# A change to a kernel

A Trainium2 kernel in Tile. Each change is traced through the code before it is run; then its result is given, and at the end why.

## The reference

~~~python
import numpy as np
import jax
import jax.numpy as jnp
def _softmax(x, axis=-1):
    return jax.nn.softmax(x, axis=axis)
def _gelu(x):
    return jax.nn.gelu(x, approximate=True)
def _silu(x):
    return jax.nn.silu(x)
def _sigmoid(x):
    return jax.nn.sigmoid(x)
def _layernorm(x, axis=-1, eps=1e-05):
    m = jnp.mean(x, axis=axis, keepdims=True)
    v = jnp.var(x, axis=axis, keepdims=True)
    return (x - m) / jnp.sqrt(v + eps)
def _scatter_add(tgt, idx, src, axis=0):
    return tgt.at[idx].add(src)
def _segment_sum(src, seg, n):
    return jax.ops.segment_sum(src, seg, n)
kernel_name = 'mk_gnn_preln_d2_gnn_r8_21e7b8'
def setup_inputs(seed: int=0):
    np.random.seed(seed)
    _w = jnp.asarray
    def _rec_inputs():
        import jax
        import jax.numpy as jnp
        _gk = jax.random.key(seed)
        x = -0.0002117 + 1 * jax.random.normal(jax.random.fold_in(_gk, 1), (12500, 256), jnp.float32)
        src = jax.random.randint(jax.random.fold_in(_gk, 2), (200000,), 0, 12500, jnp.int32)
        dst = jnp.minimum((12500 * jax.random.uniform(jax.random.fold_in(_gk, 3), (200000,)) ** 2.0).astype(jnp.int32), 99999)
        _o = jnp.argsort(dst, stable=True)
        src = src[_o]
        dst = dst[_o]
        edge_weight = jax.random.uniform(jax.random.fold_in(_gk, 13), (200000,), jnp.float32, 0.0, 1)
        edge_weight1 = jax.random.uniform(jax.random.fold_in(_gk, 14), (200000, 1), jnp.float32, 0.0, 1)
        return (x, src, dst, edge_weight, edge_weight1)
    x, src, dst, edge_weight, edge_weight1 = _rec_inputs()
    def _L0_gnn_setup():
        import jax, jax.numpy as jnp
        import numpy as np
        N_NODES = 12500
        N_EDGES = 400000
        IN_DIM = 256
        OUT_DIM = 256
        key = jax.random.key(seed)
        k1, k2, k3, k4, k5 = jax.random.split(key, 5)
        x = jax.random.normal(k1, (N_NODES, IN_DIM), dtype=jnp.float32)
        limit = np.sqrt(6.0 / (IN_DIM + OUT_DIM)).astype(np.float32)
        weight = jax.random.uniform(k2, (IN_DIM, OUT_DIM), dtype=jnp.float32, minval=-limit, maxval=limit)
        values = jax.random.uniform(k3, (N_EDGES,), dtype=jnp.float32)
        row = jnp.sort(jax.random.randint(k4, (N_EDGES,), 0, N_NODES, dtype=jnp.int32))
        col = jax.random.randint(k5, (N_EDGES,), 0, N_NODES, dtype=jnp.int32)
        return {'x': x, 'weight': weight, 'values': values, 'row': row, 'col': col}
    _L0_gnn_all = _L0_gnn_setup()
    _L0_gnn_in = {k: v for k, v in _L0_gnn_all.items() if k in ('weight',)}
    del _L0_gnn_all
    def _L1_gnn_setup():
        import jax, jax.numpy as jnp
        import numpy as np
        BS = 512
        EMBED = 256
        NHEAD = 8
        HDIM = EMBED // NHEAD
        E = BS * BS
        def _xavier(key, shape):
            lim = float(np.sqrt(6.0 / (shape[0] + shape[1])))
            return jax.random.uniform(key, shape, jnp.float32, -lim, lim)
        key = jax.random.key(seed)
        ks = jax.random.split(key, 6)
        feats = jax.random.normal(ks[0], (BS, EMBED), jnp.float32)
        dst = jnp.repeat(jnp.arange(BS), BS)
        src = jnp.tile(jnp.arange(BS), BS)
        edge_index = jnp.stack([src, dst], axis=1).astype(jnp.int32)
        edge_attr = jnp.zeros((E, 1), jnp.float32)
        return {'feats': feats, 'edge_index': edge_index, 'edge_attr': edge_attr, 'Wq': _xavier(ks[1], (EMBED, EMBED)), 'bq': jnp.zeros((EMBED,), jnp.float32), 'Wk': _xavier(ks[2], (EMBED, EMBED)), 'bk': jnp.zeros((EMBED,), jnp.float32), 'Wv': _xavier(ks[3], (EMBED, EMBED)), 'bv': jnp.zeros((EMBED,), jnp.float32), 'Wo': _xavier(ks[4], (EMBED, EMBED)), 'bo': jnp.zeros((EMBED,), jnp.float32)}
    _L1_gnn_all = _L1_gnn_setup()
    _L1_gnn_in = {k: v for k, v in _L1_gnn_all.items() if k in ('Wq', 'bq', 'Wk', 'bk', 'Wv', 'bv', 'Wo', 'bo')}
    del _L1_gnn_all
    return {'x': x, 'src': src, 'dst': dst, 'edge_weight': edge_weight, 'edge_weight1': edge_weight1, 'L0_gnn_weight': _L0_gnn_in['weight'], 'L1_gnn_Wq': _L1_gnn_in['Wq'], 'L1_gnn_bq': _L1_gnn_in['bq'], 'L1_gnn_Wk': _L1_gnn_in['Wk'], 'L1_gnn_bk': _L1_gnn_in['bk'], 'L1_gnn_Wv': _L1_gnn_in['Wv'], 'L1_gnn_bv': _L1_gnn_in['bv'], 'L1_gnn_Wo': _L1_gnn_in['Wo'], 'L1_gnn_bo': _L1_gnn_in['bo']}
def reference(x, src, dst, edge_weight, edge_weight1, L0_gnn_weight, L1_gnn_Wq, L1_gnn_bq, L1_gnn_Wk, L1_gnn_bk, L1_gnn_Wv, L1_gnn_bv, L1_gnn_Wo, L1_gnn_bo):
    import jax
    import jax.numpy as jnp
    def _L0_gnn_ref(x, weight, values, row, col):
        import jax, jax.numpy as jnp
        import numpy as np
        N_NODES = 12500
        N_EDGES = 400000
        IN_DIM = 256
        OUT_DIM = 256
        h = x @ weight
        msgs = values[:, None] * h[col]
        out = jax.ops.segment_sum(msgs, row, num_segments=N_NODES)
        return out
    def _L1_gnn_ref(feats, edge_index, edge_attr, Wq, bq, Wk, bk, Wv, bv, Wo, bo):
        import jax, jax.numpy as jnp
        import numpy as np
        BS = 512
        EMBED = 256
        NHEAD = 8
        HDIM = EMBED // NHEAD
        E = BS * BS
        def _xavier(key, shape):
            lim = float(np.sqrt(6.0 / (shape[0] + shape[1])))
            return jax.random.uniform(key, shape, jnp.float32, -lim, lim)
        bs = feats.shape[0]
        scale = 1.0 / np.sqrt(HDIM)
        q = (feats @ Wq.T + bq).reshape(bs, NHEAD, HDIM).transpose(1, 0, 2)
        k = (feats @ Wk.T + bk).reshape(bs, NHEAD, HDIM).transpose(1, 0, 2)
        v = (feats @ Wv.T + bv).reshape(bs, NHEAD, HDIM).transpose(1, 0, 2)
        r, c = (edge_index[:, 0], edge_index[:, 1])
        qe = q[:, c, :]
        ke = k[:, r, :]
        ve = v[:, r, :]
        sim = jnp.einsum('hed,hed->eh', qe, ke) * scale
        m = jax.ops.segment_max(sim, c, num_segments=bs)
        p = jnp.exp(sim - m[c])
        s = jax.ops.segment_sum(p, c, num_segments=bs)
        attn = p / s[c]
        out_e = attn.T[..., None] * ve
        out_e = out_e.transpose(1, 0, 2).reshape(-1, NHEAD * HDIM)
        agg = jax.ops.segment_sum(out_e, c, num_segments=bs)
        return agg @ Wo.T + bo
    edge_index_t = jnp.stack([src, dst], axis=1)
    h = jnp.maximum(_layernorm(x, axis=-1), 0.0)
    x = x + _L0_gnn_ref(h, L0_gnn_weight, edge_weight, src, dst)
    h = jnp.maximum(_layernorm(x, axis=-1), 0.0)
    x = x + _L1_gnn_ref(h, edge_index_t, edge_weight1, L1_gnn_Wq, L1_gnn_bq, L1_gnn_Wk, L1_gnn_bk, L1_gnn_Wv, L1_gnn_bv, L1_gnn_Wo, L1_gnn_bo)
    return x
_drawn_inputs = setup_inputs
def setup_inputs(seed=0):
    import zlib
    import numpy as np
    out = dict(_drawn_inputs(seed))
    spreads = {'L1_gnn_bq': (0.0, 2.0),
     'L1_gnn_bk': (0.0, 2.0),
     'L1_gnn_bv': (0.0, 0.316),
     'L1_gnn_bo': (0.0, 0.316)}
    factors = {'L1_gnn_Wq': 8.0, 'L1_gnn_Wk': 8.0}
    for name, (base, spread) in spreads.items():
        noise = np.random.default_rng([zlib.crc32(name.encode()), seed]).standard_normal(out[name].shape)
        drawn = base * np.exp(spread * noise) if base else spread * noise
        out[name] = jnp.asarray(drawn.astype(out[name].dtype))
    for name, factor in factors.items():
        out[name] = (out[name] * factor).astype(out[name].dtype)
    return out
~~~

## The kernel

This version passes the check below. Parts that the changes do not touch are left out, as marked.

~~~python
from contextlib import ExitStack
import concourse.bass as bass
from concourse import mybir
from concourse.masks import make_identity
F32 = mybir.dt.float32
I32 = mybir.dt.int32
U8 = mybir.dt.uint8
I16 = mybir.dt.int16
ALU = mybir.AluOpType
AF = mybir.ActivationFunctionType
AX = mybir.AxisListType
PSUM = bass.MemoryType.PSUM
DRAM = bass.MemoryType.DRAM
N, E, D, H, DH = 12500, 200000, 256, 8, 32
P = 128
G = 512
W = G // P
# ... lines 18 to 20 left out
NPT = 3
NS = NPT * P
NB = 8
LAG = NB + 3
PRE = 3
ZC = 20
PRE0 = 4
HC = 4
# ... lines 29 to 32 left out
NJ, CB, CJ = 98, 2, 7
NR0 = P * NJ
# ... lines 35 to 39 left out
SW = 125
SCALE = float(DH) ** -0.5
def blk(g):
    return g // P, g % P
class Gnn:
    def __init__(self, tc, ins, out):
        self.tc, self.nc, self.i, self.out = tc, tc.nc, ins, out
    def consts(self, cp):
        nc = self.nc
        self.ident = cp.tile([P, P], F32, name="ident")
# ... lines 50 to 61 left out
        nc.vector.tensor_scalar(self.trash, self.pcol, float(N), None, op0=ALU.add)
# ... lines 63 to 72 left out
    def sort_consts(self, it, ic):
        nc, kp = self.nc, self.k0
# ... lines 75 to 81 left out
        self.turn = kp.tile([P, 7, P], F32, name="turn")
# ... lines 83 to 103 left out
        pc = self.tp.tile([P, G], F32, name="tps", bufs=2).rearrange("p (w e) -> p w e", e=P)
# ... lines 105 to 108 left out
    def prep_a(self, b):
        nc, cp, wp = self.nc, self.kp, self.wp
# ... lines 111 to 117 left out
        if b < NPT:
# ... lines 119 to 122 left out
            K = wp.tile([P, G], F32, name="K")
# ... lines 124 to 151 left out
    def sort(self, b):
        nc, wp, tp = self.nc, self.wp, self.tp
        K, V = self.KW
# ... lines 155 to 160 left out
        def stage(d, flip=False, kp=None, vp=None):
# ... lines 162 to 164 left out
            if kp is None:
                kp = tp.tile([P, G], F32, name="kp", bufs=1)[:, :G // 2].rearrange("p (n m) -> p n m", m=d)
                nc.scalar.copy(kp, c)
            else:
                kp = halves(kp, d, flip)[1]
# ... lines 170 to 174 left out
            K = wp.tile([P, G], F32, name="K")
# ... lines 176 to 182 left out
        def turned(t):
            ps = tp.tile([P, G], F32, name="tps", bufs=2)
            for w in range(W):
                nc.tensor.transpose(ps[:, w * P:(w + 1) * P], t[:, w * P:(w + 1) * P], self.ident)
            return ps
# ... lines 188 to 193 left out
        for k in range(10, 17):
            kt, vt = turned(K), turned(V)
            K = wp.tile([P, G], F32, name="K")
            nc.vector.tensor_tensor(K.rearrange("p (w e) -> p w e", e=P), kt.rearrange("p (w e) -> p w e", e=P),
                                    self.turn[:, k - 10][:, None, :].to_broadcast([P, W, P]), op=ALU.mult)
            V = wp.tile([P, G], F32, name="W")
# ... lines 200 to 206 left out
            K = wp.tile([P, G], F32, name="K")
            nc.scalar.copy(K, kt)
            V = wp.tile([P, G], F32, name="W")
# ... lines 210 to 232 left out
        br = tp.tile([P, G], F32, name="tps", bufs=2)[:, :P]
# ... lines 234 to 252 left out
        self.part[b] = dT, eT, sT, gs, cs
    def layernorm_relu(self, xt, h, r=P):
        mv = self.ln_stats(xt, r)
        sd = self.ln_root(mv, r)
        self.ln_scale(sd, mv, r)
        self.ln_norm(xt, h, sd, r)
    def ln_stats(self, xt, r):
        nc, wp = self.nc, self.wp
        st = wp.tile([P, 6], F32, name="st")
        nc.vector.bn_stats(st[:r], xt[:r])
        mv = wp.tile([P, 2], F32, name="mv", bufs=5)
        nc.vector.bn_aggr(mv[:r], st[:r])
        return mv
    def ln_root(self, mv, r):
        sd = self.wp.tile([P, 2], F32, name="sd", bufs=5)
        self.nc.scalar.activation(sd[:r, 0:1], mv[:r, 1:2], AF.Sqrt, bias=self.eps[:r])
        return sd
    def ln_scale(self, sd, mv, r):
        nc = self.nc
        nc.vector.reciprocal(sd[:r, 0:1], sd[:r, 0:1])
        nc.vector.scalar_tensor_tensor(sd[:r, 1:2], mv[:r, 0:1], -1.0, sd[:r, 0:1], op0=ALU.mult, op1=ALU.mult)
    def ln_norm(self, xt, h, sd, r):
        self.nc.scalar.activation(h[:r], xt[:r], AF.Relu, bias=sd[:r, 1:2], scale=sd[:r, 0:1])
    def load_l0(self, g):
        nc, wp = self.nc, self.wp
        b, p = blk(g)
        v = nc.sync.value_load(self.gi[b][p:p + 1, 0:1], min_val=0, max_val=N - P)
        xt = wp.tile([P, D], F32, name="xt")
        nc.sync.dma_start(xt, self.i["x"][bass.ds(v, P), :])
        sr = wp.tile([P, W, P], I16, name="sr")
        nc.sync.dma_start(sr.rearrange("p w e -> p (w e)"),
                          bass.AP(tensor=self.SR.tensor, offset=self.SR.offset + p * G, ap=[[0, P], [1, G]]))
        self.ld[g] = xt, sr
    def bank(self):
        return self.tp.tile([P, G], F32, name="pg", bufs=2)
    def group_l0(self, g):
        nc, wp = self.nc, self.wp
        p = blk(g)[1]
        xt, sr = self.ld.pop(g)
        h = wp.tile([P, D], F32, name="h", bufs=3)
        self.layernorm_relu(xt, h)
        pt = self.tp.tile([P, 2, P], F32, name="pt", bufs=1)
        for k in range(2):
            nc.tensor.transpose(pt[:, k], h[:, k * P:(k + 1) * P], self.ident)
        ht = wp.tile([P, 2, P], F32, name="ht", bufs=3)
        nc.scalar.copy(ht, pt)
        ph = self.bank()[:, :D]
        for k in range(2):
            nc.tensor.matmul(ph, ht[:, k], self.w0[:, k], start=(k == 0), stop=(k == 1))
        hw = wp.tile([P, D], F32, name="hw")
        nc.scalar.copy(hw, ph)
# ... lines 304 to 309 left out
        for w in range(W):
            nc.vector.tensor_scalar(oh[:, w], self.iop, self.cl0[:, p, w:w + 1], self.cew[:, p, w:w + 1],
                                    op0=ALU.is_equal, op1=ALU.mult)
            nc.vector.scalar_tensor_tensor(scr, S[:, w], 1.0, self.lower, op0=ALU.mult, op1=ALU.mult,
                                           accum_out=cnt[:, w:w + 1])
        tr = wp.tile([P, W], F32, name="tr", bufs=1)
        nc.vector.tensor_scalar(tr, cnt, 0.0, self.trash, op0=ALU.is_gt, op1=ALU.mult)
# ... lines 317 to 323 left out
        nc.scalar.copy(ct, pct)
        ms = wp.tile([P, W, D], F32, name="ms")
        for a in range(W // 2):
            pm = self.bank().rearrange("p (c d) -> p c d", d=D)
            for c in range(2):
                nc.tensor.matmul(pm[:, c], ct[:, 2 * a + c], hw, start=True, stop=True)
            nc.scalar.copy(ms[:, 2 * a:2 * a + 2], pm)
        for w in range(W):
            nc.gpsimd.indirect_dma_start(
                out=self.A[0], out_offset=bass.IndirectOffsetOnAxis(ap=idx[:, w:w + 1], axis=0),
                in_=ms[:, w], in_offset=None, compute_op=ALU.add)
        yield
    def hidden(self):
        nc, wp, tp = self.nc, self.wp, self.tp
        nt = (N + P - 1) // P
        X, Y, T = {}, {}, {}
        def rows(t, c):
            n = min(HC * P, N - c * HC * P) // P
            return t[c * HC * P:(c * HC + n) * P].rearrange("(k p) d -> p k d", p=P), n
        def load(c):
            X[c] = wp.tile([P, HC, D], F32, name="xh", bufs=3)
            v, n = rows(self.i["x"], c)
            nc.sync.dma_start(X[c][:, :n], v)
            if N - (c * HC + n) * P < P and n < HC:
                nc.sync.dma_start(X[c][:N % P, n], self.i["x"][N - N % P:N])
        def tile_of(i):
            return divmod(i, HC) + (min(P, N - i * P),)
        def stats(i):
            c, j, r = tile_of(i)
            if j == 0 and (c + 2) * HC < nt:
                load(c + 2)
            T[i] = {"mv": self.ln_stats(X[c][:, j], r)}
        def root(i):
            r = tile_of(i)[2]
            T[i]["sd"] = self.ln_root(T[i]["mv"], r)
        def scale(i):
            self.ln_scale(T[i]["sd"], T[i]["mv"], tile_of(i)[2])
        def norm(i):
            c, j, r = tile_of(i)
            h = T[i]["h"] = wp.tile([P, D], F32, name="h", bufs=3)
            self.ln_norm(X[c][:, j], h, T[i]["sd"], r)
        def turn(i):
            r = tile_of(i)[2]
            pt = T[i]["pt"] = tp.tile([P, 2, P], F32, name="pt", bufs=1)
            for k in range(2):
                nc.tensor.transpose(pt[:, k, :r], T[i]["h"][:r, k * P:(k + 1) * P], self.ident[:r, :r])
        def turned(i):
            r = tile_of(i)[2]
            ht = T[i]["ht"] = wp.tile([P, 2, P], F32, name="ht", bufs=3)
            nc.scalar.copy(ht[:, :, :r], T[i]["pt"][:, :, :r])
        def mult(i):
            r = tile_of(i)[2]
            ph = T[i]["ph"] = self.bank()[:, :D]
            for k in range(2):
                nc.tensor.matmul(ph[:r], T[i]["ht"][:, k, :r], self.w0[:, k], start=(k == 0), stop=(k == 1))
        def put(i):
            c, j, r = tile_of(i)
            if j == 0:
                Y[c] = wp.tile([P, HC, D], F32, name="yh")
            nc.scalar.copy(Y[c][:r, j], T.pop(i)["ph"][:r])
            if j == HC - 1 or i == nt - 1:
                v, n = rows(self.HW, c)
                nc.sync.dma_start(v, Y[c][:, :n])
                if r < P:
                    nc.sync.dma_start(self.HW[N - r:N], Y[c][:r, n])
        load(0)
        load(1)
        fs = ((turn, 4), (mult, 5), (stats, 0), (scale, 2), (root, 1), (norm, 3), (turned, 4), (put, 5))
# ... lines 392 to 396 left out
    def load_s(self, g):
        nc = self.nc
        b, p = blk(g)
        hg = self.hg[g] = self.wp.tile([P, W, D], F32, name="hg", bufs=PRE0 + 2)
        for w in range(W):
            nc.gpsimd.indirect_dma_start(out=hg[:, w], out_offset=None, in_=self.HW,
                                         in_offset=bass.IndirectOffsetOnAxis(ap=self.part[b][0][:, w * P + p:w * P + p + 1],
                                                                             axis=0))
    def onehot_s(self, g):
        b, p = blk(g)
        _, eT, sT, _, _ = self.part[b]
        oh = self.ohs[g] = self.wp.tile([P, W, P], F32, name="ohs")
        for w in range(W):
            c = slice(w * P + p, w * P + p + 1)
            self.nc.vector.tensor_scalar(oh[:, w], self.iop, sT[:, c], eT[:, c], op0=ALU.is_equal, op1=ALU.mult)
    def sum_s(self, g):
        nc = self.nc
        b, p = blk(g)
        oh, hg = self.ohs.pop(g), self.hg.pop(g)
        pg = self.pgs[g] = self.bank()[:, :D]
        for w in range(W):
            if p and w == W - 1:
                nc.tensor.matmul(pg[0:1], self.part[b][4][:, p:p + 1], self.wn[g - 1], start=False, stop=False)
            nc.tensor.matmul(pg, oh[:, w], hg[:, w], start=(w == 0), stop=(w == W - 1))
        self.wn.pop(g - 1, None)
# ... lines 422 to 428 stand in the diff
            wn = self.wn[g] = self.wp.tile([P, D], F32, name="wn")
# ... lines 430 to 438 stand in the diff
        xv = self.i["x"].rearrange("n d -> (n d)").rearrange("(p f) -> p f", p=P)
        n = N * D // P // ZC
        for j in range(ZC):
            s = slice(j * n, (j + 1) * n)
            yield lambda s=s: eng.dma_start(tv[:, s], xv[:, s])
    def zero_agg(self, z, eng):
        w = D + H
        q, m = divmod(N + P, P)
        nz = z.shape[1] // w
# ... lines 448 to 452 left out
    def prep_b(self):
        nc, cp, wp = self.nc, self.kp, self.wp
        self.wt = {}
        for n in ("q", "k", "v", "o"):
# ... lines 457 to 459 left out
            for k in range(2):
                for a in range(2):
                    nc.tensor.transpose(pw[:, k, a * P:(a + 1) * P], raw[:, a, k * P:(k + 1) * P], self.ident)
            self.wt[n] = pw
            if n in "kv":
                if n == "k":
                    self.wkv = self.wk.tile([P, 2, 2 * D], F32, name="wkv", bufs=1)
                o = self.wkv[:, :, (n == "v") * D:(n == "v") * D + D]
            else:
                t = (cp if n == "o" else self.wk).tile([P, 2, D], F32, name="wt" + n, bufs=1)
                self.wt[n] = t
                o = t
            nc.scalar.copy(o, pw)
        self.bias = self.wk.tile([P, 3, D], F32, name="bias", bufs=1)
        self.bo = cp.tile([P, D], F32, name="bo")
        for k, n in enumerate(("k", "v", "q", "o")):
            v = self.i["L1_gnn_b" + n]
            nc.sync.dma_start(self.bias[:, k] if n != "o" else self.bo, bass.AP(tensor=v.tensor, offset=v.offset, ap=[[0, P], [1, D]]))
    def rows(self, t, c, n):
        return t[:NR0].rearrange("(p j) d -> p j d", p=P)[:, c * n:(c + 1) * n]
    def project(self):
        nc, wp, tp = self.nc, self.wp, self.tp
        X, KV, Q, HT = {}, {}, {}, {}
        def head(i):
            c, j = divmod(i, CB)
            if j == 0:
                X[c] = wp.tile([P, CB, D], F32, name="x1", bufs=4)
                nc.sync.dma_start(X[c], self.rows(self.A[NPT], c, CB))
                KV[c] = wp.tile([P, CB, 2 * D], F32, name="kvo")
                Q[c] = wp.tile([P, CB, D], F32, name="qo")
            h = wp.tile([P, D], F32, name="h", bufs=4)
            self.layernorm_relu(X[c][:, j], h)
            pt = tp.tile([P, 2, P], F32, name="pt", bufs=2)
            for k in range(2):
                nc.tensor.transpose(pt[:, k], h[:, k * P:(k + 1) * P], self.ident)
            ht = HT[i] = wp.tile([P, 2, P], F32, name="ht", bufs=3)
            nc.scalar.copy(ht, pt)
        def tail(i):
            c, j = divmod(i, CB)
            ht = HT.pop(i)
            pkv = tp.tile([P, 2 * D], F32, name="pkv", bufs=2)
            pq = tp.tile([P, D], F32, name="pq", bufs=2)
            for k in range(2):
                nc.tensor.matmul(pkv, ht[:, k], self.wkv[:, k], start=(k == 0), stop=(k == 1))
            for k in range(2):
                nc.tensor.matmul(pq, ht[:, k], self.wt["q"][:, k], start=(k == 0), stop=(k == 1))
            nc.vector.tensor_add(KV[c][:, j], pkv, self.bias[:, 0:2].rearrange("p a d -> p (a d)"))
            nc.vector.tensor_add(Q[c][:, j], pq, self.bias[:, 2])
            if j == CB - 1:
                nc.scalar.dma_start(self.rows(self.KV, c, CB), KV.pop(c))
                nc.sync.dma_start(self.rows(self.Q, c, CB), Q.pop(c))
        with self.tc.manual_schedule(engines={mybir.EngineType.PE}):
            for i in range(NJ + 1):
                if i < NJ:
                    head(i)
                if i > 0:
                    tail(i - 1)
    def load_prev_rows(self, t, v, b):
# ... lines 518 to 525 left out
        else:
# ... lines 527 to 530 left out
            nc.sync.dma_start(t[r:r + 1, TAIL + 1:, None],
                              bass.AP(tensor=v.tensor, offset=v.offset + E - 1,
                                      ap=[[1, 1], [0, G - TAIL - 1], [1, 1]]))
    def prep_s(self, b):
        nc, wp = self.nc, self.wp
        ng = min(P, NG - b * P)
        df, gb = self.df[b], self.gb[b]
        base, last = gb[:, 1:2], gb[:, 2:3]
        pi = wp.tile([P, G], I32, name="pi", bufs=1)
        self.load_prev_rows(pi, self.i["dst"], b)
        pf = wp.tile([P, G], F32, name="pf", bufs=1)
        nc.vector.tensor_copy(pf, pi)
        sl = wp.tile([P, G], F32, name="sl", bufs=1)
        nc.vector.tensor_scalar(sl, df, base, None, op0=ALU.subtract)
        bad = wp.tile([P, G], F32, name="bad", bufs=1)
        nc.vector.tensor_scalar(bad, sl, float(QW - 1), None, op0=ALU.is_gt)
        nc.vector.tensor_scalar(sl, sl, 0.0, 255.0, op0=ALU.max, op1=ALU.min)
        su = wp.tile([P, G], U8, name="su", bufs=1)
        nc.vector.tensor_copy(su, sl)
        nc.sync.dma_start(self.SL[b * P:b * P + ng], su[:ng])
        top = wp.tile([P, 1], F32, name="top")
        nc.vector.tensor_sub(top, last, base)
        ne = wp.tile([P, 1], F32, name="ne")
        nc.vector.tensor_scalar(ne, top, 0.0, None, op0=ALU.not_equal)
        t = wp.tile([P, G], F32, name="t", bufs=1)
        nc.vector.tensor_scalar(t, sl, 0.0, float(QW), op0=ALU.is_equal, op1=ALU.mult)
        isl = wp.tile([P, G], F32, name="isl", bufs=1)
        nc.vector.tensor_scalar(isl, sl, top, ne, op0=ALU.is_equal, op1=ALU.mult)
        nc.vector.tensor_tensor(t, t, sl, op=ALU.max)
        nc.vector.scalar_tensor_tensor(sl, sl, float(QW + 1), isl, op0=ALU.subtract, op1=ALU.mult)
        nc.vector.tensor_sub(sl, sl, t)
        self.nsl[b] = self.kp.tile([P, P, W], F32, name=f"nsl{b}")
        self.cols(sl, ng, [self.nsl[b]])
        mk = wp.tile([P, G + 4], F32, name="mk", bufs=1)
        nc.vector.tensor_tensor(t, pf, df, op=ALU.not_equal)
        nc.vector.tensor_scalar(mk[:, :G], t, NEG, None, op0=ALU.mult)
        nc.vector.memset(mk[:, 0:1], NEG)
        nc.vector.memset(mk[:, G:], NEG)
        nc.sync.dma_start(self.MK[b * P:b * P + ng], mk[:ng])
        nc.sync.dma_start(self.PD[b * 2 * P:(b + 1) * 2 * P].rearrange("(p c) -> p c", c=2), gb[:, 1:3])
        nc.vector.tensor_tensor(t, pf, df, op=ALU.is_gt)
        nc.vector.tensor_tensor(bad, bad, t, op=ALU.max)
        nc.vector.tensor_reduce(self.fl[:, b, 1:2], bad, op=ALU.max, axis=AX.X)
        if b < NPT:
            return
        nc.vector.tensor_scalar(bad, self.l0r, float(P - 1), None, op0=ALU.is_gt)
        nc.vector.tensor_tensor(bad, bad, t, op=ALU.max)
        nc.vector.tensor_reduce(self.fl[:, b, 0:1], bad, op=ALU.max, axis=AX.X)
    def load_l1(self, g):
        nc, wp = self.nc, self.wp
        b, p = blk(g)
        i = g % SB
        if i == 0:
# ... lines 584 to 586 left out
            nc.sync.dma_start(sl[:, :ns].rearrange("p g e -> p (g e)"),
                              bass.AP(tensor=self.SL.tensor, offset=self.SL.offset + g * G, ap=[[0, QW], [1, ns * G]]))
            self.sb[g // SB] = qt, sl
        qt, sl = self.sb[g // SB]
        v = self.base[g] = nc.sync.value_load(self.gi[b][p:p + 1, 1:2], min_val=0, max_val=N - 1)
        nc.sync.dma_start(qt[:, i], self.Q[bass.ds(v, QW), :])
        kv = wp.tile([P, W, 2 * D], F32, name="kvt", bufs=LAG + PRE + 1)
        for w in range(W):
            nc.gpsimd.indirect_dma_start(out=kv[:, w], out_offset=None, in_=self.KV,
                                         in_offset=bass.IndirectOffsetOnAxis(ap=self.csi[b][:, p, w:w + 1], axis=0))
        self.ld[g] = qt[:, i], sl[:, i], kv
    def onehot_t(self, g):
        nc = self.nc
        oht = self.wp.tile([QW, W, P], F32, name="oht")
        sl = self.ld[g][1].rearrange("p (w e) -> p w e", w=W)
        nc.scalar.activation(oht, sl, AF.Abs, bias=self.npcol[:QW])
        nc.scalar.activation(oht, oht, AF.Relu, bias=1.0, scale=-1.0)
# ... lines 604 to 610 left out
        nc.scalar.activation(oh, oh, AF.Relu, bias=1.0, scale=-1.0)
        self.oh[g] = oh
    def similarity(self, g):
        nc, wp, tp = self.nc, self.wp, self.tp
        i = g % NB
        qt, _, kv = self.ld[g]
# ... lines 617 to 627 left out
    def softmax_steps(self, k):
        nc, wp, tp = self.nc, self.wp, self.tp
        nb = min(NB, NG - k * NB)
        R = nb * H
        T = {}
# ... lines 633 to 674 left out
    def weigh(self, g):
        kv, pv = self.ld.pop(g)[2], self.pv[g]
# ... lines 677 to 679 left out
    def aggregate(self, g):
        nc, wp, tp = self.nc, self.wp, self.tp
# ... lines 682 to 700 left out
        self.ld, self.sim, self.pb, self.oht, self.oh, self.pv, self.pg = {}, {}, {}, {}, {}, {}, {}
        self.sb, self.base = {}, {}
# ... lines 703 to 736 left out
    def merge_steps(self):
        nc, wp, tp = self.nc, self.wp, self.tp
# ... lines 739 to 742 left out
        T = {}
# ... lines 744 to 747 left out
        def loads():
# ... lines 749 to 751 left out
            nc.sync.dma_start(pdr, bass.AP(tensor=pd.tensor, offset=pd.offset, ap=[[0, P], [1, KB * P]]))
            nc.sync.dma_start(pdc[:, :, None], bass.AP(tensor=pd.tensor, offset=pd.offset, ap=[[1, P], [P, KB], [1, 1]]))
            T.update(pdr=pdr, S=S, pdc=pdc)
        def same():
# ... lines 756 to 760 left out
            for k in range(KB):
                nc.vector.tensor_scalar(S[:, k], pdr[:, k * P:(k + 1) * P], pdc[:, k:k + 1], None, op0=ALU.is_equal)
                nc.vector.scalar_tensor_tensor(scr, S[:, k], 1.0, self.lower, op0=ALU.mult, op1=ALU.mult,
                                               accum_out=cnt[:, k:k + 1])
            nc.vector.tensor_scalar(tr, cnt, 0.0, self.trash, op0=ALU.is_gt, op1=ALU.mult)
# ... lines 766 to 771 left out
            nc.vector.tensor_scalar(mk[:, 1:NR], mk[:, 1:NR], NEG, None, op0=ALU.mult)
# ... lines 773 to 777 left out
        def factors():
# ... lines 779 to 784 left out
            nc.scalar.activation(m, f, AF.Exp, scale=SCALE)
        def factor_cols():
            pf = T["pf"] = tp.tile([P, G], F32, name="ps", bufs=1)[:, :KB * H].rearrange("p (k h) -> p k h", h=H)
            fc = T["fc"] = wp.tile([P, KB, H], F32, name="fc", bufs=1)
            for k in range(KB):
                r = size(k)
                nc.tensor.transpose(pf[:r, k], T["m"][:, k * P:k * P + r], self.ident[:H, :H])
            nc.scalar.copy(fc[:, :KF], pf[:, :KF])
            if KF < KB:
                nc.scalar.copy(fc[:size(KF), KF], pf[:size(KF), KF])
# ... lines 795 to 797 left out
        def block(k):
            r, rt, fc = size(k), T["rt"], T["fc"]
            sc = wp.tile([P, D + H], F32, name="scm", bufs=2)
            nc.vector.tensor_tensor(sc[:r, :D].rearrange("p (h d) -> p h d", h=H),
                                    rt[:r, k, :D].rearrange("p (h d) -> p h d", h=H),
                                    fc[:r, k, :, None].to_broadcast([r, H, DH]), op=ALU.mult)
            nc.vector.tensor_mul(sc[:r, D:], rt[:r, k, D:], fc[:r, k])
            pg = tp.tile([P, D + H], F32, name="pg", bufs=2)
# ... lines 806 to 809 left out
            nc.scalar.copy(ms[:r], pg[:r])
            nc.gpsimd.indirect_dma_start(
                out=self.AG, out_offset=bass.IndirectOffsetOnAxis(ap=T["idx"][:r, k:k + 1], axis=0),
# ... lines 813 to 817 left out
    def output(self):
        nc, wp, tp = self.nc, self.wp, self.tp
        X, AN, O, AT = {}, {}, {}, {}
        def head(i):
            c, j = divmod(i, CJ)
            if j == 0:
                a = wp.tile([P, CJ, D + H], F32, name="ac")
                nc.sync.dma_start(a, self.rows(self.AG, c, CJ))
                X[c] = wp.tile([P, CJ, D], F32, name="xc")
                nc.scalar.dma_start(X[c], self.rows(self.A[NPT], c, CJ))
                nc.gpsimd.tensor_add(X[c], X[c], self.bo[:, None, :].to_broadcast([P, CJ, D]))
# ... lines 829 to 832 left out
                nc.vector.tensor_tensor(AN[c].rearrange("p j (h d) -> p j h d", h=H),
                                        a[:, :, :D].rearrange("p j (h d) -> p j h d", h=H),
                                        s[:, :, :, None].to_broadcast([P, CJ, H, DH]), op=ALU.mult)
                O[c] = wp.tile([P, CJ, D], F32, name="o")
            pt = tp.tile([P, 2, P], F32, name="ptc", bufs=2)
            for k in range(2):
                nc.tensor.transpose(pt[:, k], AN[c][:, j, k * P:(k + 1) * P], self.ident)
            at = AT[i] = wp.tile([P, 2, P], F32, name="at")
            nc.scalar.copy(at, pt)
        def tail(i):
            c, j = divmod(i, CJ)
            at = AT.pop(i)
            po = tp.tile([P, D], F32, name="poc", bufs=3)
            for k in range(2):
                nc.tensor.matmul(po, at[:, k], self.wt["o"][:, k], start=(k == 0), stop=(k == 1))
            nc.vector.tensor_add(O[c][:, j], po, X[c][:, j])
            if j == CJ - 1:
                self.store_rows(c, O.pop(c))
# ... lines 851 to 866 left out
    def flags(self):
        nc, wp = self.nc, self.wp
        r = wp.tile([P, 2], F32, name="flr")
        nc.vector.tensor_reduce(r, self.fl.rearrange("p b c -> p c b"), op=ALU.max, axis=AX.X)
        pt = self.tp.tile([P, 2, P], F32, name="pt", bufs=1)[:2, 0]
        nc.tensor.transpose(pt, r, self.ident)
        m = wp.tile([2, 1], F32, name="flm")
        nc.vector.tensor_reduce(m, pt, op=ALU.max, axis=AX.X)
        self.fi = self.kp.tile([2, 1], I32, name="fi")
        nc.vector.tensor_copy(self.fi, m)
    def flag(self, k):
        return self.nc.values_load(self.fi[k:k + 1, 0:1], min_val=0, max_val=1)
    def edge_cols(self, i, names):
        nc, wp = self.nc, self.wp
        out = []
        for n, v, dt in names:
            t = wp.tile([SW, 1], dt, name="e" + n, bufs=1)
            nc.sync.dma_start(t, v[bass.ds(i * SW, SW)][:, None])
            out.append(t)
        return out
    def gather(self, name, tab, idx, width):
        t = self.wp.tile([SW, width], F32, name=name, bufs=1)
        self.nc.gpsimd.indirect_dma_start(out=t, out_offset=None, in_=tab,
                                          in_offset=bass.IndirectOffsetOnAxis(ap=idx[:, 0:1], axis=0))
        return t
    def row_of(self, col):
        pt = self.tp.tile([SW, SW], F32, name="prow", bufs=1)
        self.nc.tensor.transpose(pt, col.to_broadcast([SW, SW]), self.ident[:SW, :SW])
        return pt
    def same(self, idx):
        nc, wp = self.nc, self.wp
# ... lines 898 to 903 left out
        nc.vector.scalar_tensor_tensor(scr, S, 1.0, self.lower[:SW, :SW], op0=ALU.mult, op1=ALU.mult, accum_out=cnt)
        nc.vector.tensor_scalar(cnt, cnt, 0.0, self.trash[:SW], op0=ALU.is_gt, op1=ALU.mult)
        first = wp.tile([SW, 1], I32, name="sfirst", bufs=1)
        nc.vector.tensor_tensor(first, cnt, f, op=ALU.max)
        return S, first
    def add_rows(self, tab, S, first, val, width):
        nc = self.nc
        ps = self.tp.tile([SW, width], F32, name="padd", bufs=1)
        nc.tensor.matmul(ps, S, val, start=True, stop=True)
        t = self.wp.tile([SW, width], F32, name="sadd", bufs=1)
        nc.scalar.copy(t, ps)
        nc.gpsimd.indirect_dma_start(out=tab, out_offset=bass.IndirectOffsetOnAxis(ap=first[:, 0:1], axis=0),
# ... lines 916 to 922 stand in the diff
            with tc.For_i(0, E // SW, 1) as i:
                si, di, ew = self.edge_cols(i, (("s", I["src"], I32), ("d", I["dst"], I32), ("w", I["edge_weight"], F32)))
                msg = self.gather("sx", self.HW, di, D)
                nc.vector.tensor_scalar(msg, msg, ew, None, op0=ALU.mult)
                S, first = self.same(si)
                self.add_rows(self.A[NPT], S, first, msg, D)
    def rest_l1(self):
        tc, nc, I = self.tc, self.nc, self.i
        with tc.If(self.flag(1) > 0), tc.tile_pool(name="ws", bufs=1) as self.wp, \
                tc.tile_pool(name="ps", bufs=1, space=PSUM) as self.tp:
# ... lines 933 to 937 left out
            z = wp.tile([P, (N + P + P - 1) // P * H], F32, name="zm")
            nc.vector.memset(z, NEG)
            nm = (N + P) // P
            nc.sync.dma_start(self.MT[:nm * P].rearrange("(p j) d -> p (j d)", p=P), z[:, :nm * H])
            nc.sync.dma_start(self.MT[nm * P:], z[:N + P - nm * P, :H])
            with tc.For_i(0, E // SW, 1) as i:
                si, di = self.edge_cols(i, (("s", I["src"], I32), ("d", I["dst"], I32)))
                q = self.gather("sq", self.Q, di, D)
                kv = self.gather("skv", self.KV, si, 2 * D)
                old = self.gather("sm", self.MT, di, H)
                nc.vector.tensor_mul(q, q, kv[:, :D])
                sim = wp.tile([SW, H], F32, name="ssim")
                nc.vector.tensor_reduce(sim, q.rearrange("p (h d) -> p h d", h=H), op=ALU.add, axis=AX.X)
                nc.sync.dma_start(self.SS[bass.ds(i * SW, SW), :], sim)
                S, first = self.same(di)
                nc.vector.tensor_scalar(S, S, 1.0, -NEG, op0=ALU.subtract, op1=ALU.mult)
                new = wp.tile([SW, H], F32, name="snew")
                for hh in range(H):
                    t = wp.tile([SW, SW], F32, name="smx")
                    nc.vector.tensor_tensor(t, self.row_of(sim[:, hh:hh + 1]), S, op=ALU.add)
                    nc.vector.tensor_reduce(new[:, hh:hh + 1], t, op=ALU.max, axis=AX.X)
                nc.vector.tensor_tensor(new, new, old, op=ALU.max)
                nc.gpsimd.indirect_dma_start(out=self.MT, out_offset=bass.IndirectOffsetOnAxis(ap=first[:, 0:1], axis=0),
                                             in_=new, in_offset=None)
            with tc.For_i(0, E // SW, 1) as i:
                si, di = self.edge_cols(i, (("s", I["src"], I32), ("d", I["dst"], I32)))
                kv = self.gather("skv", self.KV, si, 2 * D)
                m = self.gather("sm", self.MT, di, H)
                sim = wp.tile([SW, H], F32, name="ssim")
                nc.sync.dma_start(sim, self.SS[bass.ds(i * SW, SW), :])
                nc.vector.tensor_sub(sim, sim, m)
                pv = wp.tile([SW, D + H], F32, name="spv")
                nc.scalar.activation(pv[:, D:], sim, AF.Exp, scale=SCALE)
                nc.vector.tensor_tensor(pv[:, :D].rearrange("p (h d) -> p h d", h=H),
                                        kv[:, D:].rearrange("p (h d) -> p h d", h=H),
                                        pv[:, D:][:, :, None].to_broadcast([SW, H, DH]), op=ALU.mult)
                S, first = self.same(di)
                self.add_rows(self.AG, S, first, pv, D + H)
    def layer0(self):
        tc, nc = self.tc, self.nc
        ET = mybir.EngineType
        with tc.tile_pool(name="k0", bufs=1) as self.k0, tc.tile_pool(name="w0", bufs=2) as self.wp, \
                tc.tile_pool(name="p0", bufs=1, space=PSUM) as self.tp:
            self.z = self.k0.tile([P, N * D // P // ZC], F32, name="z")
            nc.vector.memset(self.z, 0.0)
# ... lines 983 to 989 stand in the diff
            todo = {}
# ... lines 991 to 1000 stand in the diff
                        fill.pop(0)()
            with tc.manual_schedule(engines={ET.SP, ET.PE, ET.DVE, ET.Activation, ET.Pool}):
                self.prep_a(0)
                nc.sync.dma_start(self.w0, self.i["L0_gnn_weight"].rearrange("(k p) o -> p k o", p=P))
                fills(2)
                rest = [self.sort(0), self.hidden()]
                s, gs, live = 0, [], None
                while rest or live:
                    for f in list(rest):
                        if next(f, self) is self:
                            rest.remove(f)
                    if s == 3:
                        self.prep_a(NPT)
                        for g in range(NS, NS + 2):
                            self.load_l0(g)
                        gs = list(range(NS, NG))
                    if s > 10:
                        if live is None and gs:
                            g = gs.pop(0)
                            live = self.group_l0(g)
                        if live is not None and next(live, self) is self:
                            live = None
                            if gs and gs[0] + 1 < NG:
                                self.load_l0(gs[0] + 1)
                    if s > 0:
                        fills(2)
                    s += 1
                for g in range(PRE0):
                    self.load_s(g)
                self.onehot_s(0)
# ... lines 1031 to 1037 stand in the diff
                        job = self.sort(b + 1)
                    if t < NS:
                        if t + PRE0 < NS:
# ... lines 1041 to 1047 stand in the diff
                        while quota >= 1.0:
                            quota -= 1.0
                            if next(job, self) is self:
                                job, quota = None, 0.0
# ... lines 1052 to 1064 stand in the diff
                        fill2.pop(0)()
                assert job is None and not fill and not fill2
    def run(self, hook=lambda k, n: None):
        tc, nc = self.tc, self.nc
        SP = mybir.EngineType.SP
        self.df, self.gb, self.gi, self.csi, self.nsl = {}, {}, {}, {}, {}
        with ExitStack() as es:
# ... lines 1072 to 1078 stand in the diff
            self.SL = self.dp.tile([NG, G], U8, name="SL")
            self.MK = self.dp.tile([NG, G + 4], F32, name="MK")
            self.PD = self.dp.tile([NBLK * 2 * P], F32, name="PD")
            self.PR = self.dp.tile([2 * NG, D + H], F32, name="PR")
            self.MT = self.dp.tile([N + P, H], F32, name="MT")
            self.SS = self.dp.tile([E, H], F32, name="SS")
            self.AG = self.dp.tile([N + P, D + H], F32, name="AG")
            self.fl = cp.tile([P, NBLK, 2], F32, name="fl")
            self.pm = cp.tile([H, NBT * NB * 2], F32, name="pm")
# ... lines 1088 to 1098 stand in the diff
                                                 mybir.EngineType.Activation, mybir.EngineType.Pool}):
                    self.layer1()
            hook(self, "l1")
            self.rest_l1()
            hook(self, "m")
            with tc.tile_pool(name="w3", bufs=3) as self.wp, tc.tile_pool(name="p3", bufs=1, space=PSUM) as self.tp:
                self.output()
def gnn_kernel(tc, x, src, dst, edge_weight, edge_weight1, L0_gnn_weight, L1_gnn_Wq, L1_gnn_bq, L1_gnn_Wk,
               L1_gnn_bk, L1_gnn_Wv, L1_gnn_bv, L1_gnn_Wo, L1_gnn_bo, out):
# ... lines 1108 to 1111 left out
def kernel(**inputs):
# ... lines 1113 to 1122 left out
    args["out"] = nc.dram_tensor("out_0", (N, D), F32, kind="ExternalOutput").ap()
# ... lines 1124 to 1127 left out
~~~

## The check

Each version is built for the chip and then run in the instruction-level simulator with its race detector on. The run must end, and the outputs must be finite and agree with the reference within bounds. A version can fail by a data race, a semaphore race, a deadlock, NaN or inf, wrong values, a read of memory that it has not written, or a refusal by the build. The simulator fills memory that was never written with NaN and refuses most reads of bytes that still belong to an earlier tile. Tile gives a tile its slot at its first write; tiles of one tag take their slots in the order in which the code first writes them, while other ready work may be reordered; a deadlock over slots is found when the kernel is built. The race detector takes semaphore waits and drains, with what follows from them, as order. Queue order serves between TensorE's matmuls and transposes, except in the row-tile case below; on another engine it does not order a compute instruction's write after an earlier compute instruction's read, whatever the distance. It also counts as data races, when nothing orders them, two engines on one PSUM bank and 32-partition quadrant, reads included; two matmuls from different row tiles of one tiling mode into one bank and quadrant; and two Pool instructions in which different Q7 cores both read or both write the same 16 partitions, the cores being counted from each operand's start partition. A wait on an engine's compute instruction covers its earlier compute instructions. Most reads of SBUF or PSUM bytes last written under another tensor's name are refused, padding included.

## Change 1, to the kernel above

~~~diff
--- before.py
+++ after.py
@@ -422,7 +422,7 @@
     def window_s(self, g):
         b, p = blk(g)
         v = self.base[g] = self.nc.sync.value_load(self.part[b][3][p:p + 1, 0:1], min_val=0, max_val=N - 1)
-        tw = self.tw[g] = self.wp.tile([P, D], F32, name="tw", bufs=5)
+        tw = self.tw[g] = self.wp.tile([P, D], F32, name="tw", bufs=4)
         self.nc.sync.dma_start(tw, self.A[b][bass.ds(v, P), :])
     def carry_s(self, g):
         if g % P < P - 1:
@@ -430,9 +430,48 @@
             self.nc.scalar.copy(wn, self.pgs[g])
     def store_s(self, g):
         nc = self.nc
-        ws = self.wp.tile([P, D], F32, name="ws", bufs=3)
+        ws = self.wp.tile([P, D], F32, name="ws", bufs=4)
         nc.vector.tensor_add(ws, self.pgs.pop(g), self.tw.pop(g))
-        nc.sync.dma_start(self.A[1 + blk(g)[0]][bass.ds(self.base.pop(g), P), :], ws)
+        v = self.base.pop(g)
+        nc.sync.dma_start(self.A[1 + blk(g)[0]][bass.ds(v, P), :], ws)
+        if blk(g)[0] == NPT - 1:
+            self.X[g] = dict(x=ws, base=v)
+    def project_s(self, t):
+        nc, wp, tp, X = self.nc, self.wp, self.tp, self.X
+        def turn(X):
+            X["pt"] = tp.tile([P, 2, P], F32, name="pt", bufs=1)
+            for k in range(2):
+                nc.tensor.transpose(X["pt"][:, k], X["h"][:, k * P:(k + 1) * P], self.ident)
+        def mult(X):
+            X["kv"] = tp.tile([P, G], F32, name="tps", bufs=2)
+            X["q"] = tp.tile([P, G], F32, name="kp", bufs=1)[:, :D]
+            for k in range(2):
+                nc.tensor.matmul(X["kv"], X["ht"][:, k], self.wkv[:, k], start=(k == 0), stop=(k == 1))
+            for k in range(2):
+                nc.tensor.matmul(X["q"], X["ht"][:, k], self.wt["q"][:, k], start=(k == 0), stop=(k == 1))
+        def stats(X):
+            X["mv"] = self.ln_stats(X["x"], P)
+        def root(X):
+            X["sd"] = self.ln_root(X["mv"], P)
+        def scale(X):
+            self.ln_scale(X["sd"], X["mv"], P)
+        def norm(X):
+            X["h"] = wp.tile([P, D], F32, name="h", bufs=3)
+            self.ln_norm(X["x"], X["h"], X["sd"], P)
+        def turned(X):
+            X["ht"] = wp.tile([P, 2, P], F32, name="ht", bufs=3)
+            nc.scalar.copy(X["ht"], X["pt"])
+        def put(X):
+            kv = wp.tile([P, G], F32, name="K")
+            nc.vector.tensor_add(kv, X["kv"], self.bias[:, 0:2].rearrange("p a d -> p (a d)"))
+            q = wp.tile([P, D], F32, name="hw")
+            nc.vector.tensor_add(q, X["q"], self.bias[:, 2])
+            nc.sync.dma_start(self.KV[bass.ds(X["base"], P), :], kv)
+            nc.sync.dma_start(self.Q[bass.ds(X["base"], P), :], q)
+        for f, k in ((turn, 3), (mult, 4), (stats, 0), (root, 0), (scale, 1), (norm, 2), (turned, 3), (put, 4)):
+            if t - 1 - k in X:
+                f(X[t - 1 - k])
+        X.pop(t - 5, None)
     def init_table(self, k, eng):
         nc = self.nc
         tv = self.A[k][:N].rearrange("n d -> (n d)").rearrange("(p f) -> p f", p=P)
@@ -916,7 +955,7 @@
                                      in_=t, in_offset=None, compute_op=ALU.add)
     def rest_l0(self):
         tc, nc, I = self.tc, self.nc, self.i
-        with tc.If(self.flag(0) > 0), tc.tile_pool(name="ws", bufs=1) as self.wp, \
+        with tc.tile_pool(name="ws", bufs=1) as self.wp, \
                 tc.tile_pool(name="ps", bufs=1, space=PSUM) as self.tp:
             for f in self.init_table(NPT, nc.sync):
                 f()
@@ -983,7 +1022,7 @@
             self.zrow = self.z[:, :D]
             self.consts(self.kp)
             self.w0 = self.k0.tile([P, 2, D], F32, name="w0")
-            self.ld, self.part, self.hg, self.ohs, self.pgs, self.wn, self.tw, self.base = [{} for _ in range(8)]
+            self.ld, self.part, self.hg, self.ohs, self.pgs, self.wn, self.tw, self.base, self.X = [{} for _ in range(9)]
             fill = list(self.init_table(0, nc.sync)) + [
                 lambda k=k: nc.sync.dma_start(self.A[k][N:], self.zrow) for k in range(NPT + 1)]
             fill2 = list(self.zero_agg(self.z[:, :D + H], nc.sync))
@@ -991,10 +1030,9 @@
             def at(t, *fs):
                 todo.setdefault(t, []).extend(fs)
             for b in range(NBLK):
-                at(262 + 10 * b, lambda b=b: self.prep_s(b))
-            at(310, self.flags)
-            at(320, self.prep_b)
-            at(330, lambda: nc.sync.dma_start(self.Q[NR0:], self.zrow[:N + P - NR0]))
+                at(162 + 20 * b, lambda b=b: self.prep_s(b))
+            at(248, self.prep_b)
+            at(300, self.flags)
             def fills(n):
                 for _ in range(n):
                     if fill:
@@ -1031,7 +1069,7 @@
                 for g in range(2):
                     self.window_s(g)
                 job, quota = None, 0.0
-                for t in range(NS + 1):
+                for t in range(NS + 6):
                     b, p = blk(t)
                     if p == 2 and b + 1 < NPT:
                         self.prep_a(b + 1)
@@ -1041,7 +1079,7 @@
                             self.load_s(t + PRE0)
                         if t + 1 < NS:
                             self.onehot_s(t + 1)
-                    if t > 0:
+                    if 0 < t <= NS:
                         self.carry_s(t - 1)
                     if job is not None and p > 3:
                         quota += 1.14
@@ -1052,13 +1090,14 @@
                                 break
                     if t < NS and p >= 1 and t + 2 < (b + 1) * P:
                         self.window_s(t + 2)
-                    if t > 0:
+                    if 0 < t <= NS:
                         self.store_s(t - 1)
                     if t < NS and p == 0:
                         for g in range(t if b else 2, t + 3):
                             self.window_s(g)
                     if t < NS:
                         self.sum_s(t)
+                    self.project_s(t)
                     for f in todo.get(t, []):
                         f()
                     if t >= 130 and t % 2 == 0 and fill2:
@@ -1072,7 +1111,7 @@
             cp = es.enter_context(tc.tile_pool(name="c", bufs=1))
             self.dp = es.enter_context(tc.tile_pool(name="dram", bufs=1, space=DRAM))
             self.kp = cp
-            self.KV = self.dp.tile([NR0, 2 * D], F32, name="KV")
+            self.KV = self.dp.tile([N + P, 2 * D], F32, name="KV")
             self.Q = self.dp.tile([N + P, D], F32, name="Q")
             self.SR = self.dp.tile([NG - NS, G], I16, name="SR")
             self.HW = self.dp.tile([N, D], F32, name="HW")
@@ -1088,11 +1127,12 @@
             self.A = [self.dp.tile([N + P, D], F32, name=f"acc{k}") for k in range(NPT + 1)]
             with tc.tile_pool(name="wk", bufs=1) as self.wk:
                 self.layer0()
-                self.rest_l0()
                 hook(self, "l0")
-                with tc.tile_pool(name="wB", bufs=2) as self.wp, \
-                        tc.tile_pool(name="pB", bufs=1, space=PSUM) as self.tp:
-                    self.project()
+                with tc.If(self.flag(0) > 0):
+                    self.rest_l0()
+                    with tc.tile_pool(name="wB", bufs=2) as self.wp, \
+                            tc.tile_pool(name="pB", bufs=1, space=PSUM) as self.tp:
+                        self.project()
             hook(self, "b")
             with tc.tile_pool(name="w1", bufs=2) as self.wp, tc.tile_pool(name="p1", bufs=1, space=PSUM) as self.tp:
                 with tc.manual_schedule(engines={SP, mybir.EngineType.PE, mybir.EngineType.DVE,
~~~

### Trace

1. The diff, in order.
- `window_s`: tag `tw` goes from 5 to 4 slots.
- `store_s`: tag `ws` goes from 3 to 4 slots. `base` is kept, and for block `NPT - 1` the pair (`ws`, base) enters `self.X`.
- `project_s` is new. It uses PSUM tags `pt` (1), `tps` (2) and `kp` (1), and SBUF tags `h`, `ht`, `K`, `hw`, `mv`, `sd`, `st`. It writes DRAM `KV` and `Q` in windows of P rows.
- `rest_l0` loses its own `If`.
- `layer0`: `X` dict added. `prep_s` moves to 162, 182, 202, 222, `prep_b` to 248 and `flags` to 300. The store of zeros to `self.Q[NR0:]` is removed.
- Loop: `NS + 6` trips with guards `0 < t <= NS`, and `project_s(t)` follows `sum_s`.
- `KV` grows from NR0 = 12544 rows to N + P = 12628.
- `run`: `rest_l0` and `project` are both inside `If(self.flag(0) > 0)`.

2. Slots of `tw`. At a middle trip t = 300, `window_s(302)` comes before `store_s(299)`. Live tiles are 299, 300, 301 and 302, which is four. The slot wanted is that of 298, whose add was issued at trip 299. At t = 256, `store_s(255)` runs first, then windows 256, 257 and 258 are made. Four slots are enough.

3. Slots of `ws`. `ws(g)` is written at t = g + 1. `stats` reads it in that trip and `norm` at t = g + 3. The fourth successor is written at t = g + 5, so neither the norm nor the store meets a slot cycle.

4. The pipeline from its first trip. At t = 257, `X[256]` exists and `stats` and `root` run. `scale` runs at 258, `norm` at 259, `turn` and `turned` at 260, and `mult` and `put` at 261. `X.pop(t - 5)` at 261 removes 256 after its `put`. The last group, 383, is stored at t = 384 and put at t = 388. The loop ends at t = 389, so no group is lost.

5. PSUM in that pipeline. `pt` is written and drained by `turned` in one trip. `kp` and one `tps` slot are filled by `mult` and read by `put` in one trip. `pkv` is 512 fp32, exactly one bank. Its K and Q results are in different tiles, so their `start` flags do not clear each other. PE never waits for an instruction placed behind it in these lines. `put` has one PSUM input per VectorE add, which is legal.

6. Could the earlier `prep_s` and `prep_b` meet `sort(2)` inside a held `tps` or `kp` tile? Trips 162 to 248 lie in block 1, where `job` can be active. The yields of `sort`, the body of `cols`, and the PSUM tag of `prep_b` are left out. Nothing printed shows a cycle; the point stays open. `prep_b` at 248 does precede `mult` at 261, so `wkv`, `wt["q"]` and `bias` have writers.

7. Are values in the projected windows right? `ws(g)` holds the table rows plus group g's sums. Rows at and after the next base are incomplete, but the next group writes them again to the same `KV` and `Q` rows. `put` runs in group order and Tile orders the overlapping DRAM writes. The row shared by two groups receives the carry through `self.wn`. Rows below N therefore end with the same x that `A[NPT]` holds.

8. The tail of `Q`: who writes it now? Before, `project` wrote `Q[:12544]` and the removed lambda wrote `Q[12544:12628]`, so the whole table was written. Now, with flag 0 at zero, the only printed writer is `nc.sync.dma_start(self.Q[bass.ds(X["base"], P), :], q)`. Block 2 has 65536 edges with uniform `src` over 12500 nodes, about 5.24 per node. A sorted group of 512 spans about 98 nodes, with a deviation of a few nodes. Its last base is near 12402, so the last window ends near row 12530. Rows about 12530 to 12627 of `Q` have no writer.

9. Does anything read those rows? `load_l1` does: `nc.sync.dma_start(qt[:, i], self.Q[bass.ds(v, QW), :])`, with v up to N - 1. `dst` is 12500·u², whose density near the top is 200000/(2·12500) = 8 edges per node. The last group holds 200000 - 390·512 = 320 edges, about 40 nodes, so its base is near 12460. The previous one covers 64 nodes, with a base near 12396. The value of `QW` is on a left-out line. `prep_s` uses slots `QW` and `QW + 1` in addition, which fits QW = 126 for 128 partitions. The last read then covers about 12460 to 12586, some 55 rows beyond the written part. Even QW = 96 would reach 12556. Only a QW of about 70 or less would stay inside, and groups near the top already span 64 nodes, leaving very little margin.

10. Do the extra rows matter? `onehot_t` makes weights with `Abs` and `Relu` over `QW` partitions, and `qt` is the operand they select from. Edges never select rows past N - 1, so the weights there are 0. A matmul contraction over those partitions still forms 0·NaN = NaN, which reaches every column of the query product. The printed lines have no mask on `qt`. The body of `similarity` is left out, but `qt` is loaded with all `QW` rows and the one-hot has the same `QW` partitions.

11. Could the conditional path fill the tail? `with tc.If(self.flag(0) > 0)` runs only for irregular input, and its `project` stops at NR0 = 12544. With these draws, spans of about 98 are far below 128, so the flag is expected to be 0. The zeros put at `A[k][N:]` are not `Q` rows; through `tw` they reach only the rows inside the last window.

12. `KV` has a similar unwritten tail, but its gathers use `src` indices below 12500, so that tail is not read. The `output` reads are from `A[NPT]` and `AG`. `flags` at 300 follows all four `prep_s` calls and the last sort. Its `pt` use falls between trips, after `turned` has released the slot.

13. Weighing. The slot changes and the pipeline hold, and the interleaving in step 6 is only a possible trouble. The fault that follows from the printed lines is the removed fill of `Q`'s tail combined with coverage ending near row 12530. The last `dst` group loads NaN rows, and zero weights do not remove them. The bytes belong to `Q` itself and were never any earlier tile's, so the expected symptom is NaN arising on the way in layer 1, rather than a refusal for stale ownership.

Verdict before the run: it produces NaN or inf (chance of passing: 12 in 100).

### Result

The version produced NaN or inf.

~~~text
NonfiniteError: Q_61 has 6656 nan elements, 27.083333333333332%
~~~

## Trying a fix

Steps 8 and 9 found it: 6656 elements are 26 rows of D = 256, and 27.08333% makes the read 96 rows. `Q` needs finite rows from `N` up, not merely from `NR0`: windows end short of `NR0`. `KV` has no such read.

~~~diff
--- before.py
+++ after.py
@@ -1034,4 +1034,5 @@
             at(248, self.prep_b)
             at(300, self.flags)
+            at(330, lambda: nc.sync.dma_start(self.Q[N:], self.zrow))
             def fills(n):
                 for _ in range(n):
~~~

The store writes rows 12500 to 12627, exactly the P rows of `zrow`, so a 96-row read from any base up to N - 1 finds written bytes. Later windows may overwrite some with finite values. The store adds no tile and sits at the old trip. The remaining risk is a second fault behind this one: a row below N that no window of the last block covers, or a race between dynamic `KV` or `Q` windows. Chance of passing: 82 in 100.

The patched version passed the check.

The pass confirms that finite rows in `Q` from `N` up remove the NaN, and that neither a race nor an uncovered row showed behind it; the patched version was not run on a chip. The patch is a cure. It gives up the removal of the fill, which returns at trip 330 and now starts at `N`; the windowed projection stays. That `KV` has no such read rests on the left-out lines that build `csi`.

## Why change 1 failed

The rule comes from the check: memory never written is filled with NaN, and a fixed-width read takes every row of its range, whether an edge selects it or not. In the passing kernel `project` wrote `Q[:NR0]` and the lambda at 330 wrote `Q[NR0:]`, so all N + P = 12628 rows had a writer.

On a chip the rows hold old bytes. Likely zero one-hot weights hide finite ones but not NaN or inf. `similarity` is left out, so harm there is unsettled (not run).

The trace in hindsight. The verdict before the run was right. Steps 8 and 9 decided it, and the patched version bears them out.

Step 9 is false in "which fits QW = 126" and "some 55 rows beyond the written part". The message gives 96 rows read and 26 unwritten. Its own fallback, "Even QW = 96 would reach 12556", is the case that occurred. The value of `QW` was a guess from a left-out line. Step 5 also misnames a tile: `pkv` belongs to `project`, while the 512-wide tile of `project_s` is `X["kv"]` of tag `tps`; its size of one bank is right.

Step 10 rested on the left-out body of `similarity`; the message names `Q` itself, so the NaN is met at the read, before any product.

The pass settles the doubt of step 6 about a slot cycle, since the version was built and ran to its end.

To carry over. When a full-table write is replaced by data-dependent windows, or a fill is removed, check that every row of every read still has a writer. Compare the end of the last written window with the last fixed-width read, and count the rows that zero weights are meant to mask.
